# A change to a kernel

A Trainium2 kernel in raw Bass. Each change is traced through the code before it is run; then its result is given, and at the end why.

## The inputs

From the reference program:

~~~python
kernel_name = 'mk_adaln_ffn_d4_seqx_r8_746b77'
~~~

The reference program's inputs, by name, type and shape:

~~~text
x: float32 [64, 32, 512]
itok_B_8_3872: int32 [64]
itok_B_1_14: int32 [64]
itok_B_0_7: int32 [64]
itok_B_9_3973: int32 [64]
L0_cond_log_dt: float32 [32]
L0_cond_C: float32 [32, 64, 2]
L0_cond_log_A_real: float32 [32, 64]
L0_cond_A_imag: float32 [32, 64]
L0_cond_D: float32 [32]
L0_ffn_weight_fp8: float8_e4m3fn [512, 512]
L0_ffn_weight_scale: float32 [1]
L1_cond_weight: float32 [16, 512, 512]
L1_ffn_w1: float32 [1376, 512]
L1_ffn_w2: float32 [1376, 512]
L1_ffn_w3: float32 [512, 1376]
L2_cond_W: float32 [512, 512]
L2_cond_Wr: float32 [8, 512]
L2_cond_A: float32 [8, 16, 512]
L2_cond_B: float32 [8, 512, 16]
L2_ffn_Wq: float32 [64, 512]
L2_ffn_Wr: float32 [48, 64]
L2_ffn_aux_keys: float32 [128, 64]
L2_ffn_aux_values: float32 [128, 512]
L2_ffn_Wvd: float32 [32, 512]
L2_ffn_Wvu: float32 [512, 32]
L2_ffn_Wu1: float32 [128, 512]
L2_ffn_bu1: float32 [128]
L2_ffn_Wu2: float32 [1, 128]
L2_ffn_bu2: float32 [1]
L2_ffn_gate_w1: float32 []
L2_ffn_gate_bias: float32 []
L2_ffn_log_rel: float32 [128]
L3_cond_conv_w: float32 [1, 1, 5]
L3_ffn_W: float32 [512, 512]
L3_ffn_b: float32 [512]
L3_ffn_A: float32 [512, 32]
L3_ffn_Bmat: float32 [32, 512]
L3_ffn_LiMEs: float32 [8, 32]
~~~

## The kernel

This version passes the check below. Parts that the changes do not touch are left out, as marked.

~~~python
import numpy as np
import concourse.bass as bass
from concourse import mybir
from contextlib import ExitStack
f32 = mybir.dt.float32
f16 = mybir.dt.float16
bf16 = mybir.dt.bfloat16
i32 = mybir.dt.int32
u8 = mybir.dt.uint8
u16 = mybir.dt.uint16
ALU = mybir.AluOpType
ACT = mybir.ActivationFunctionType
AX = mybir.AxisListType
P = 128
NB, S, D = 64, 32, 512
TOK = NB * S
DC = D // P
TB = 4
TW = TOK // TB
NT = TW // P
TT = TOK // P
MODES = 64
LA, LC = 16, 32
PAD = P
KROW = PAD + D
GH = 2
HG = S // GH
ADAPT = 16
GB = 8
NGR = (NB + ADAPT * (GB - 1)) // GB
HID = 1376
HCH = [min(P, HID - P * c) for c in range((HID + P - 1) // P)]
NH = len(HCH)
E, R = 8, 16
BOT, RDIM, NSLOT, VB = 64, 48, 128, 32
RANK = 32
BLK = 64
HALF = 1408
SENT = 6
CMULT = 67
ANCH = TOK // 2
NF4 = np.array([-1.0, -0.6961928009986877, -0.5250730514526367, -0.39491748809814453, -0.28444138169288635,
                -0.18477343022823334, -0.09105003625154495, 0.0, 0.07958029955625534, 0.16093020141124725,
                0.24611230194568634, 0.33791524171829224, 0.44070982933044434, 0.5626170039176941,
                0.7229568362236023, 1.0], np.float32)
BOUNDS = ((NF4[:-1] + NF4[1:]) * np.float32(0.5)).astype(np.float32)
STEPS = (NF4[1:] - NF4[:-1]).astype(np.float32)
STEEP = 2.0 ** 40
ROUND = float(1.5 * 2 ** 23)
# ... lines 50 to 52 left out
TWO_PI = 2 * np.pi
PI_A = float(np.float32(6.28125))
PI_B = float(np.float32(np.round((TWO_PI - 6.28125) * 2 ** 21) / 2 ** 21))
PI_C = float(np.float32(TWO_PI - 6.28125 - PI_B))
C_ID = 0
C_MUL = C_ID + P
C_PH = C_MUL + CMULT
C_IOTA = C_PH + CMULT
C_L = C_IOTA + P
C_LREV = C_L + DC
C_PCOL = C_LREV + DC
C_BND = C_PCOL + 1
C_COLS = C_BND + len(BOUNDS)
# ... lines 66 to 83 left out
def build(nc, A, out):
    ctx = ExitStack()
    with ctx:
        def sb(name, shape, dt=f32):
            return ctx.enter_context(nc.sbuf_tensor(name, shape, dt))
        ps = ctx.enter_context(nc.psum_tensor("ps", [P, 8, 512], f32))
        kpad = nc.dram_tensor("kpad", [S, KROW], f32, kind="Internal")
        X = sb("X", [P, DC, TOK])
        Yp = sb("Yp", [P, DC * TOK + GB * S])
        Up = sb("Up", [P, DC, TOK + (GB - 1) * S])
        yf = Yp[:, 0:DC * TOK]
        Y = yf.rearrange("p (c n) -> p c n", c=DC)
        uf = Up[:, :, :].rearrange("p c n -> p (c n)")
        uc = uf[:, 0:DC * TOK].rearrange("p (c n) -> p c n", c=DC)
        T = sb("T", [P, 2, GH, D])
        tf = T[:, :, :, :].rearrange("p a b c -> p (a b c)")
# ... lines 100 to 108 left out
        raw = sb("raw", [P, 2, HALF])
        acc = sb("acc", [P, HALF])
        above = sb("above", [P, 2, HALF], bf16)
        amax = sb("amax", [P, 2, HALF // BLK])
        rmax = sb("rmax", [P, HALF // BLK])
        ang = w1f[:, 0:S * CMULT].rearrange("p (h m) -> p h m", h=S)
        dec = w1f[:, S * CMULT:2 * S * CMULT].rearrange("p (h m) -> p h m", h=S)
        turn = w2f[:, 0:S * CMULT].rearrange("p (h m) -> p h m", h=S)
        n0 = S * CMULT
# ... lines 118 to 129 left out
        leni = sb("leni", [P, 2, NB], i32)
        lenf = sb("lenf", [P, 2, NB])
        mnat = sb("mnat", [P, DC, NB])
        mrev = sb("mrev", [P, DC, NB])
        idc_i = sb("idc_i", [NB, 1], i32)
        idr_i = sb("idr_i", [NB, NB], i32)
        idc = sb("idc", [NB, 1])
# ... lines 137 to 144 left out
        order = sb("order", [1, NB + ADAPT + 1 + NGR], i32)
        WS = w3f[:, 0:2 * DC * D].rearrange("p (s c o) -> p s c o", s=2, c=DC)
# ... lines 147 to 180 left out
        def cut(n, parts=P):
            a = free[0]
            free[0] += n
            assert free[0] <= DC * TOK
            return uf[0:parts, a:a + n]
        def tiles(n, k, parts=P):
            return cut(n * k, parts).rearrange("p (t k) -> p t k", t=n)
# ... lines 188 to 197 left out
        PR = w1f[:, 0:TT * NSLOT].rearrange("p (t k) -> p t k", t=TT)
        oT = [w1f[:, 512 * i:512 * (i + 1)] for i in range(4)]
        PT = w1f[:, 2048:4096]
# ... lines 201 to 215 left out
        den = sb("den", [P, TT])
        gq = sb("gq", [P, 6, TT])
        s = {}
        for n in """g_u g_xs d_nrm m_ready m_used l_cst l_s4 l_w0 l_u l_x l_len l_ids l_kpad l_strip0 l_strip1 l_raw0 l_raw1 l_wa0 l_wa1 l_late l_prep l_l3w
                l_sml l_diag l_out0 l_out1 l_out2 l_out3
                v_step a_step d_ones d_mask g_mask d_ang a_ang d_pp p_k d_k d_w0 p_conv d_conv p_ffn0 d_x1
                d_oneh p_ord d_ord p_ad ad_out  d_dq p_qt a_qt p_gu a_silu d_h p_down d_x2
# ... lines 223 to 226 left out
            s[n] = ctx.enter_context(nc.semaphore(n))
        block = ctx.enter_context(nc.Block())
        UNITS = [(1, c) for c in range(NH)] + [(3, q) for q in range(4)]
        NU = len(UNITS)
        PARTS = 3 * NU
        LV = (len(NF4) - 1) // 3
        assert LV * 3 == len(BOUNDS)
        QB = np.cumsum([0] + [2 if k == 1 else (NH + 3) // 4 for k, _ in UNITS]).tolist()
        def unit_shape(u):
            return (HCH[UNITS[u][1]], 2 * D) if UNITS[u][0] == 1 else (P, HALF)
        def acc_of(u):
            return tf if u >= 5 and u % 2 else acc
        def banks_before(u):
            return QB[u] if u < 6 else QB[u - 1]
        def quant_dests(u):
            kind, c = UNITS[u]
            out_, n = [], QB[u]
            if kind == 1:
                h = HCH[c]
                for m, dst in enumerate((W1T, W2T)):
                    out_.append([(dst[:, :, c * P:c * P + h],
                                  ps[:, 6 + (n + m) % 2, :].rearrange("p (c h) -> p c h", c=DC)[:, :, 0:h])])
                return out_
            g, q = c // 2, c % 2
            rows = slice(g * 2 * P + q, (g + 1) * 2 * P, 2)
            for m, c0 in enumerate(range(0, NH, 4)):
                k = min(4, NH - c0)
                whole = sum(HCH[c0 + i] == P for i in range(k))
                src = ps[:, 6 + (n + m) % 2, :].rearrange("p (c r) -> p c r", c=4)
                pairs = [(W3T[:, c0:c0 + whole, rows], src[:, 0:whole, :])]
                if whole < k:
                    r = HCH[c0 + k - 1]
                    pairs.append((W3T[0:r, c0 + k - 1, rows], src[0:r, k - 1, :]))
                out_.append(pairs)
            return out_
        def tok(tb):
            return slice(tb * TW, (tb + 1) * TW)
        def tile(tb, t):
            return slice(tb * TW + t * P, tb * TW + (t + 1) * P)
        @block.sync
        def _(sp):
            sp.dma_start(cst[:, :], A["const"]).then_inc(s["l_cst"], 16)
            for half in range(2):
                r = slice(half * MODES, (half + 1) * MODES)
                sp.dma_start(sm[r, 1, :], A["log_A_real"]).then_inc(s["l_s4"], 16)
                sp.dma_start(sm[r, 2, :], A["A_imag"]).then_inc(s["l_s4"], 16)
                sp.dma_start(sm[r, 3, :], A["C_re"]).then_inc(s["l_s4"], 16)
                sp.dma_start(sm[r, 4, :], A["C_im"]).then_inc(s["l_s4"], 16)
            sp.dma_start(sm[:, 0, :], A["log_dt"].partition_broadcast(P)).then_inc(s["l_s4"], 16)
            sp.dma_start(sm[0:1, 5, :], A["Dskip"].partition_broadcast(1)).then_inc(s["l_s4"], 16)
            sp.dma_start(leni[:, 0, :], A["len0"].partition_broadcast(P)).then_inc(s["l_len"], 16)
            sp.dma_start(leni[:, 1, :], A["len3"].partition_broadcast(P)).then_inc(s["l_len"], 16)
            sp.dma_start(w0u, A["w0"].bitcast(u8).rearrange("(c p) o -> p c o", p=P)).then_inc(s["l_w0"], 16)
            sp.dma_start(wsc[:, :], A["w0scale"].partition_broadcast(P)).then_inc(s["l_w0"], 16)
            for c in range(DC):
                sp.dma_start(uc[:, c, :], A["xconv"][c]).then_inc(s["l_u"], 16)
            def load_unit(u):
                kind, c = UNITS[u]
                if u >= 2:
                    sp.wait_ge(s["m_ready"], 15 * (u - 1))
                    sp.wait_ge(s[f"l_raw{u % 2}"], 32 * (u // 2))
                slot = raw[:, u % 2, :]
                got = s[f"l_raw{u % 2}"]
                if kind == 1:
                    h = HCH[c]
                    sp.dma_start(slot[0:h, 0:D], A["w1"][c * P:c * P + h, :]).then_inc(got, 16)
                    sp.dma_start(slot[0:h, D:2 * D], A["w2"][c * P:c * P + h, :]).then_inc(got, 16)
                else:
                    g, q = c // 2, c % 2
                    o = q * (2 * HID - HALF)
                    for k in range(2):
                        cols = slice(k * HALF // 2, (k + 1) * HALF // 2)
                        sp.dma_start(slot[:, cols], A["w3"][g * P:(g + 1) * P, o + cols.start:o + cols.stop]
                                     ).then_inc(got, 16)
            load_unit(0)
            sp.wait_ge(s["d_k"], 1)
            kv = kpad.ap()
            sp.dma_start(kv[:, 0:PAD], zpad).then_inc(s["l_kpad"], 16)
            sp.dma_start(kv[:, PAD:KROW].rearrange("h (a c) -> a h c", a=LA), ksb).then_inc(s["l_kpad"], 16)
            sp.wait_ge(s["l_kpad"], 32)
            for g in range(HG):
                if g >= 2:
# ... lines 309 to 312 left out
                if g == 1:
                    sp.dma_start(X[:, :, :], A["xT"].rearrange("(c p) n -> p c n", p=P)).then_inc(s["l_x"], 16)
                    sp.wait_ge(s["d_w0"], 1)
                    load_unit(1)
                if g % 4 == 3:
                    load_unit(g // 4 + 2)
            for a in range(ADAPT):
                if a == 0:
                    sp.wait_ge(s["d_ord"], 1)
# ... lines 322 to 325 left out
                    sp.wait_ge(s[f"l_wa{a % 2}"], 16 * (a // 2))
                sp.dma_start(WS[:, a % 2, :, :], A["wa"][a].rearrange("(c p) o -> p c o", p=P)
                             ).then_inc(s[f"l_wa{a % 2}"], 16)
                if a % 3 == 2:
                    load_unit(6 + a // 3)
            for u in range(11, NU):
                load_unit(u)
            sp.wait_ge(s["m_ready"], 15 * NU)
            for dst, name in ((l2a, "l2a"), (l2u, "wu1"), (l2q, "wq"), (l3a, "l3a"), (wvd, "wvd")):
                sp.dma_start(dst, A[name].rearrange("(c p) o -> p c o", p=P)).then_inc(s["l_late"], 16)
            sp.dma_start(l2b, A["l2b"]).then_inc(s["l_late"], 16)
            sp.wait_ge(s["p_qt"], QB[NU])
            sp.dma_start(l2w, A["l2w"].rearrange("(c p) o -> p c o", p=P)).then_inc(s["l_late"], 16)
            sp.dma_start(avT, A["avT"].rearrange("(c p) o -> p c o", p=P)).then_inc(s["l_prep"], 16)
            sp.dma_start(wvu, A["wvu"]).then_inc(s["l_prep"], 16)
            sp.wait_ge(s["p_down"], TB * NH)
            sp.dma_start(bm, A["bmat"]).then_inc(s["l_prep"], 16)
            sp.dma_start(aT, A["l3aT"]).then_inc(s["l_prep"], 16)
            sp.dma_start(l3w, A["l3w"].rearrange("(c p) o -> p c o", p=P)).then_inc(s["l_l3w"], 16)
            sp.dma_start(diag, A["diag"]).then_inc(s["l_diag"], 16)
            for n in range(TB * DC):
                tb, oc = n // DC, n % DC
                sp.wait_ge(s["d_o"], n + 1)
                sp.dma_start(out[oc * P:(oc + 1) * P, tok(tb)], oT[n % 4]).then_inc(s[f"l_out{n % 4}"], 16)
            for i in range(4):
                sp.wait_ge(s[f"l_out{i}"], 16 * TB * DC // 4)
        @block.gpsimd
        def _(pool):
            pool.dma_start(idc_i[:, :], A["ids"].rearrange("(n a) -> n a", a=1)).then_inc(s["l_ids"], 16)
            pool.dma_start(idr_i[:, :], A["ids"].partition_broadcast(NB)).then_inc(s["l_ids"], 16)
            for dst, src in ((l2r[:, :, :], A["wr"].rearrange("(c p) o -> p c o", p=P)), (rq48[:, :], A["wrq"]),
                             (akT[0:BOT, :], A["akT"]),
# ... lines 358 to 366 left out
                             (lc_i[:, :], A["len3"].rearrange("(n a) -> n a", a=1))):
                pool.dma_start(dst, src).then_inc(s["l_sml"], 16)
            for q in range(4):
                src = A["lang"][q]
                pool.dma_start(lan_i[q * S:(q + 1) * S, :], src.partition_broadcast(S)).then_inc(s["l_sml"], 16)
            pool.wait_ge(s["d_mask"], 1)
            for c in range(DC):
                pool.wait_ge(s["l_u"], 16 * DC)
                v = uc[:, c, :].rearrange("p (h b) -> p h b", b=NB)
                nc.gpsimd.tensor_tensor(v, v, mrev[:, c:c + 1, :].to_broadcast([P, S, NB]), ALU.mult
                                        ).then_inc(s["g_u"], 1)
            pool.wait_ge(s["d_ord"], 1)
            pool.wait_ge(s["d_x1"], TB * DC)
            with pool.Fori(0, NB) as t:
                b = pool.value_load(order[0:1, bass.ds(t, 1)], min_val=0, max_val=NB - 1)
                pool.tensor_copy(Y[:, :, bass.ds(t * S, S)], X[:, :, bass.ds(b * S, S)]).then_inc(s["g_xs"], 1)
            nc.gpsimd.memset(Yp[:, DC * TOK:], 0.0).then_inc(s["g_xs"], GB)
            for tb in range(TB):
                pool.wait_ge(s["a_c2"], tb + 1)
                pool.wait_ge(s["p_c2"], tb + 1)
                nc.gpsimd.tensor_tensor(X[:, :, tok(tb)], X[:, :, tok(tb)], Y[:, :, tok(tb)], ALU.add
                                        ).then_inc(s["g_xc"], 1)
            pool.wait_ge(s["d_mx"], 1)
            nc.gpsimd.partition_all_reduce(gm4, mx4, P, bass.bass_isa.ReduceOp.absmax).then_inc(s["g_mx"], 1)
        NSML = 16 * 20
        @block.scalar
        def _(act):
# ... lines 394 to 397 left out
            def levels(k):
                u = k // 3
                h, w = unit_shape(u)
                act.wait_ge(s["d_nrm"], u + 1)
                for i in range(LV * (k % 3), LV * (k % 3 + 1)):
                    m = 15 * u + i
                    if m >= 2:
                        act.wait_ge(s["m_used"], m - 1)
                    nc.scalar.activation(above[0:h, m % 2, 0:w], raw[0:h, u % 2, 0:w], ACT.Relu,
                                         scale=STEEP, bias=cst[0:h, C_BND + i:C_BND + i + 1]).then_inc(s["m_ready"], 1)
            def evac_quant(u):
                for m, pairs in enumerate(quant_dests(u)):
                    act.wait_ge(s["p_qt"], QB[u] + m + 1)
                    for dst, src in pairs:
                        last = nc.scalar.activation(dst, src, ACT.Copy)
                    last.then_inc(s["a_qt"], 1)
            k = 0
            for g in range(HG):
                if g % 4 < 3:
                    levels(k)
                    if k % 3 == 0 and k:
                        evac_quant(k // 3 - 1)
                    k += 1
            for tb in range(3):
                levels(k)
                if k % 3 == 0:
                    evac_quant(k // 3 - 1)
                k += 1
            act.wait_ge(s["d_ord"], 1)
            act.sem_inc(s["ad_out"], 2)
            for a in range(ADAPT):
                if a < 15:
                    levels(k)
                    k += 1
                lo = act.value_load(order[0:1, NB + a:NB + a + 1], min_val=0, max_val=NGR)
                hi = act.value_load(order[0:1, NB + a + 1:NB + a + 2], min_val=0, max_val=NGR)
                with act.If(lo < hi), act.Fori(lo, hi) as g:
                    t = act.value_load(order[0:1, bass.ds(g + (NB + ADAPT + 1), 1)], min_val=0, max_val=NB - 1)
                    act.wait_ge(s["p_ad"], g + 2)
                    act.activation(Up[:, :, bass.ds(t * S, GB * S)],
                                   gslot[:, bass.ds(g % 2, 1), :, :].rearrange("p a c n -> p (a c) n"),
                                   ACT.Copy).then_inc(s["ad_out"], 1)
                if a % 3 == 0:
                    evac_quant(4 + a // 3)
            for n in range(TB * NH):
                h = HCH[n % NH]
                if n < NH:
                    levels(k)
                    if n % 3 == 0 and n:
                        evac_quant(k // 3 - 1)
                    k += 1
                act.wait_ge(s["p_gu"], n + 1)
                if n >= 2:
                    act.wait_ge(s["d_h"], n - 1)
                nc.scalar.activation(sg[n % 2][0:h, :], ps[0:h, n % 2, :], ACT.Silu).then_inc(s["a_silu"], 1)
                if n == NH - 1:
                    while k < PARTS:
                        levels(k)
                        if k % 3 == 0:
                            evac_quant(k // 3 - 1)
                        k += 1
                    evac_quant(NU - 1)
            act.wait_ge(s["p_prep"], 1)
            nc.scalar.activation(v1, ps[0:VB, 1, 0:NSLOT], ACT.Copy).then_inc(s["a_v1"], 1)
            nc.scalar.activation(rk[0:RDIM, :], ps[0:RDIM, 0, 0:NSLOT], ACT.Copy,
                                 scale=float(RDIM ** -0.5)).then_inc(s["prep_done"], 1)
            nc.scalar.activation(w16[:, :, E:2 * E], ps[:, 2, 0:DC * E].rearrange("p (c e) -> p c e", c=DC),
                                 ACT.Copy).then_inc(s["prep_done"], 1)
            act.wait_ge(s["p_v2"], 1)
            nc.scalar.activation(v2, ps[:, 3, :], ACT.Copy).then_inc(s["prep_done"], 1)
            for tb in range(TB):
                act.wait_ge(s["p_ha"], tb + 1)
                if tb:
                    act.wait_ge(s["d_hg"], tb)
                nc.scalar.activation(ha, ps[:, 0, :], ACT.Copy).then_inc(s["a_ha"], 1)
                act.wait_ge(s["d_gl"], tb + 1)
                nc.scalar.activation(ge, ge, ACT.Exp).then_inc(s["a_ge"], 1)
# ... lines 475 to 514 left out
        def _(pe):
            def mm(o, l, r, start, stop, **kw):
                return nc.tensor.matmul(o, l, r, start=start, stop=stop, **kw)
# ... lines 518 to 527 left out
            def turn_unit(u):
                kind, c = UNITS[u]
                pe.wait_ge(s["d_dq"], u + 1)
                n = QB[u]
                acc = acc_of(u)
                groups = []
                if kind == 1:
                    h = HCH[c]
                    for m in range(2):
                        groups.append([(ps[:, 6 + (n + m) % 2, k * P:k * P + h],
                                        acc[0:h, m * D + k * P:m * D + (k + 1) * P], h) for k in range(DC)])
                else:
                    o = (c % 2) * (HALF - HID)
                    for m, c0 in enumerate(range(0, NH, 4)):
                        groups.append([(ps[0:HCH[i], 6 + (n + m) % 2, (i - c0) * P:(i - c0 + 1) * P],
                                        acc[:, o + i * P:o + i * P + HCH[i]], P) for i in range(c0, min(c0 + 4, NH))])
                for m, group in enumerate(groups):
                    if n + m >= 2:
                        pe.wait_ge(s["a_qt"], n + m - 1)
                    else:
                        pe.wait_ge(s["d_k"], 1)
                    for dst, src, h in group:
                        last = nc.tensor.transpose(dst, src, ident[0:h, 0:h])
                    last.then_inc(s["p_qt"], 1)
            pe.wait_ge(s["g_u"], DC)
            for g in range(HG):
                pe.wait_ge(s[f"l_strip{g % 2}"], 16 * (g // 2 + 1))
# ... lines 555 to 561 left out
                            last = mm(ps[:, g % 4, o:o + NB], T[:, g % 2, k, (lb - jb) * P:(lb - jb + 1) * P],
                                      uc[:, jb, h * NB:(h + 1) * NB], jb == 0, jb == lb)
                last.then_inc(s["p_conv"], 1)
                if g % 4 == 3:
                    turn_unit(g // 4)
            pe.wait_ge(s["d_conv"], HG)
            pe.wait_ge(s["d_w0"], 1)
            pe.wait_ge(s["d_ord"], 1)
# ... lines 570 to 573 left out
                for c in range(DC):
                    last = mm(ps[:, 4 + n % 2, :], w0[:, c, oc * P:(oc + 1) * P], Y[:, c, tok(tb)], c == 0, c == DC - 1)
                last.then_inc(s["p_ffn0"], 1)
            turn_unit(4)
            pe.wait_ge(s["ad_out"], 2)
            pe.sem_inc(s["p_ad"], 1)
            for a in range(ADAPT):
# ... lines 581 to 583 left out
                with pe.If(lo < hi), pe.Fori(lo, hi) as g:
                    t = pe.value_load(order[0:1, bass.ds(g + (NB + ADAPT + 1), 1)], min_val=0, max_val=NB - 1)
                    pe.wait_ge(s["ad_out"], g + 1)
                    pe.wait_ge(s["g_xs"], t + GB)
                    for oc in range(DC):
                        for c in range(DC):
                            last = mm(gslot[:, bass.ds(g % 2, 1), oc, :].rearrange("p a n -> p (a n)"),
                                      WS[:, a % 2, c, oc * P:(oc + 1) * P],
                                      Yp[:, bass.ds(t * S + c * TOK, GB * S)], c == 0, c == DC - 1)
                    last.then_inc(s["p_ad"], 1)
                if a % 3 == 0 and a:
                    turn_unit(4 + a // 3)
            pe.wait_ge(s["ad_out"], hi + 2)
            def up(n):
                tb, c, h = n // NH, n % NH, HCH[n % NH]
                if n < NH:
                    pe.wait_ge(s["a_qt"], QB[n + 1])
                if n >= 2:
                    pe.wait_ge(s["d_h"], n - 1)
                for w, bk in ((W1T, n % 2), (W2T, 2 + n % 2)):
                    for k in range(DC):
                        last = mm(ps[0:h, bk, :], w[:, k, c * P:c * P + h], Up[:, k, tok(tb)], k == 0, k == DC - 1)
                last.then_inc(s["p_gu"], 1)
            def down(n):
                tb, c, h = n // NH, n % NH, HCH[n % NH]
                pe.wait_ge(s["d_h"], n + 1)
                if c == 0 and tb:
                    pe.wait_ge(s["d_x2"], tb * (TW // S))
                for oc in range(DC):
                    last = mm(ps[:, 4 + oc, :], W3T[0:h, c, oc * P:(oc + 1) * P], hs[0:h, c, :], c == 0, c == NH - 1)
                last.then_inc(s["p_down"], 1)
            for n in range(NH):
                up(n)
                if n % 3 == 0 and n:
                    turn_unit(9 + n // 3)
            turn_unit(13)
            turn_unit(14)
            pe.wait_ge(s["a_qt"], QB[NU])
            for n in range(TB * NH):
                down(n)
                if n + NH < TB * NH:
                    up(n + NH)
            pe.wait_ge(s["l_sml"], NSML)
            pe.wait_ge(s["l_prep"], 64)
            pe.wait_ge(s["l_late"], 16 * 7)
            pe.wait_ge(s["a_silu"], TB * NH)
            pe.wait_ge(s["d_h"], TB * NH)
# ... lines 631 to 637 left out
            mm(ps[:, 3, :], v1, wvu, True, True).then_inc(s["p_v2"], 1)
            pe.wait_ge(s["prep_done"], 4)
            for tb in range(TB):
                pe.wait_ge(s["d_x2"], NB)
                if tb:
                    pe.wait_ge(s["a_pr"], NT * tb)
                    pe.wait_ge(s["a_rq"], tb)
# ... lines 645 to 746 left out
        def _(dve):
            V = nc.vector
            count = [0]
            def link(ins):
                count[0] += 1
                ins.then_inc(s["v_step"], 1)
                dve.wait_ge(s["v_step"], count[0])
            def tt(o, a, b, op):
                link(V.tensor_tensor(o, a, b, op))
            def ts(o, a, x, y, op0, op1):
                link(V.tensor_scalar(o, a, x, y, op0, op1))
            def stt(o, a, x, b, op0, op1):
                link(V.scalar_tensor_tensor(out=o, in0=a, scalar=x, in1=b, op0=op0, op1=op1))
# ... lines 760 to 839 left out
            def cmul(xr, xi, ar, ai, br, bi):
                tt(t1, ar, br, ALU.mult)
                tt(t2, ai, bi, ALU.mult)
                tt(xr, t1, t2, ALU.subtract)
                tt(t1, ar, bi, ALU.mult)
                tt(t2, ai, br, ALU.mult)
                tt(xi, t1, t2, ALU.add)
# ... lines 847 to 885 left out
            def start_unit(u):
                h, w = unit_shape(u)
                nb = w // BLK
                dve.wait_ge(s[f"l_raw{u % 2}"], 32 * (u // 2 + 1))
                r = raw[0:h, u % 2, 0:w].rearrange("p (n k) -> p n k", k=BLK)
                am_ = amax[0:h, u % 2, 0:nb]
                link(V.tensor_reduce(am_, r, AX.X, ALU.max, apply_absolute_value=True))
                link(V.tensor_scalar(rmax[0:h, 0:nb], am_, 0.0, None, ALU.is_equal))
                tt(rmax[0:h, 0:nb], rmax[0:h, 0:nb], am_, ALU.add)
                link(V.reciprocal(rmax[0:h, 0:nb], rmax[0:h, 0:nb]))
                V.tensor_tensor(r, r, rmax[0:h, 0:nb].unsqueeze(2).to_broadcast([h, nb, BLK]), ALU.mult
                                ).then_inc(s["d_nrm"], 1)
                dve.wait_ge(s["d_nrm"], u + 1)
            def levels(k):
                u = k // 3
                h, w = unit_shape(u)
                ac = acc_of(u)[0:h, 0:w]
                if k % 3 == 0 and u:
                    dve.wait_ge(s["p_qt"], banks_before(u))
                if k % 3 == 1 and u + 1 < NU:
                    start_unit(u + 1)
                for i in range(LV * (k % 3), LV * (k % 3 + 1)):
                    m = 15 * u + i
                    dve.wait_ge(s["m_ready"], m + 1)
                    src = above[0:h, m % 2, 0:w]
                    if i == 0:
                        V.tensor_scalar(ac, src, float(STEPS[0]), float(NF4[0]), ALU.min, ALU.add
                                        ).then_inc(s["m_used"], 1)
                    else:
                        V.scalar_tensor_tensor(out=ac, in0=src, scalar=float(STEPS[i]), in1=ac,
                                               op0=ALU.min, op1=ALU.add).then_inc(s["m_used"], 1)
                    dve.wait_ge(s["m_used"], m + 1)
                if k % 3 == 2:
                    nb = w // BLK
                    acb = ac.rearrange("p (n k) -> p n k", k=BLK)
                    V.tensor_tensor(acb, acb, amax[0:h, u % 2, 0:nb].unsqueeze(2).to_broadcast([h, nb, BLK]), ALU.mult
                                    ).then_inc(s["d_dq"], 1)
                    dve.wait_ge(s["d_dq"], u + 1)
            def conv_out(g):
                dve.wait_ge(s["p_conv"], g + 1)
                V.tensor_tensor(Y.rearrange("p c (b s) -> p c s b", s=S)[:, :, g * GH:(g + 1) * GH, :],
                                ps[:, g % 4, :].rearrange("p (c k b) -> p c k b", c=DC, k=GH),
                                mnat[:, :, :].unsqueeze(2).to_broadcast([P, DC, GH, NB]), ALU.mult
                                ).then_inc(s["d_conv"], 1)
            k = 0
            start_unit(0)
            for g in range(HG):
                if g % 4 < 3:
                    levels(k)
                    k += 1
                conv_out(g)
            dve.wait_ge(s["l_x"], 16)
            for n in range(TB * DC):
                tb, oc = n // DC, n % DC
                if oc == 0 and tb < 3:
                    levels(k)
                    k += 1
                dve.wait_ge(s["p_ffn0"], n + 1)
                V.scalar_tensor_tensor(out=X[:, oc, tok(tb)], in0=ps[:, 4 + n % 2, :], scalar=wsc[:, 0:1],
                                       in1=X[:, oc, tok(tb)], op0=ALU.mult, op1=ALU.add).then_inc(s["d_x1"], 1)
            dve.wait_ge(s["d_conv"], HG)
            for c in range(DC):
                link(V.tensor_scalar(mnat[:, c, :], lenf[:, 1, :], cst[:, C_L + c:C_L + c + 1], None, ALU.is_gt))
            for a in range(ADAPT):
                if a < 15:
                    levels(k)
                    k += 1
            dve.wait_ge(s["l_sml"], NSML)
            link(V.tensor_copy(lan[:, :], lan_i[:, :]))
            tt(lbias[:, :, :], cst[:, C_IOTA:C_IOTA + E].unsqueeze(1).to_broadcast([P, TT, E]),
# ... lines 956 to 959 left out
            def hidden(n):
                h = HCH[n % NH]
                dve.wait_ge(s["a_silu"], n + 1)
                if n >= NH:
                    dve.wait_ge(s["p_down"], n - NH + 1)
                V.tensor_tensor(hs[0:h, n % NH, :], sg[n % 2][0:h, :], ps[0:h, 2 + n % 2, :], ALU.mult
                                ).then_inc(s["d_h"], 1)
            for n in range(NH):
                levels(k)
                k += 1
                hidden(n)
            while k < PARTS:
                levels(k)
                k += 1
            for n in range(TB * NH):
                if n + NH < TB * NH:
                    hidden(n + NH)
                if n % NH == NH - 1:
                    tb = n // NH
                    dve.wait_ge(s["p_down"], n + 1)
                    with dve.Fori(0, TW // S) as t:
                        b = dve.value_load(order[0:1, bass.ds(t + tb * (TW // S), 1)], min_val=0, max_val=NB - 1)
                        dve.tensor_tensor(X[:, :, bass.ds(b * S, S)], X[:, :, bass.ds(b * S, S)],
                                          ps[:, 4:8, bass.ds(t * S, S)], ALU.add).then_inc(s["d_x2"], 1)
            dve.wait_ge(s["p_down"], TB * NH)
            for i in range(SENT):
                link(V.memset(repl[:, :, 2 + i:3 + i], -1e30 * (i + 1)))
                link(V.memset(vals[:, :, E + i:E + i + 1], -1e30 * (i + 1)))
            link(V.memset(rqT[:, :], 1.0))
            link(V.memset(qT[BOT:BOT + 1, :], 1.0))
            dve.wait_ge(s["l_l3w"], 16)
            link(V.tensor_copy(w16[:, :, 0:E], l3w[:, :, 0:E]))
            dve.wait_ge(s["p_prep"], 1)
            V.tensor_scalar(akT[0:BOT, :], akT[0:BOT, :], float(BOT ** -0.5), None, ALU.mult).then_inc(s["prep_done"], 1)
            for tb in range(TB):
                dve.wait_ge(s["p_lg"], tb + 1)
# ... lines 996 to 1121 left out
def kernel(**inputs):
# ... lines 1123 to 1154 left out
    for name, a in lay.items():
        a = _np.ascontiguousarray(a)
        arrays[f"in_{name}"] = a
        A[name] = nc.dram_tensor(f"in_{name}", a.shape, _mybir.dt.from_np(a.dtype), kind="ExternalInput").ap()
    out = nc.dram_tensor("out_T", (D, TOK), f32, kind="ExternalOutput").ap()
# ... lines 1160 to 1163 left out
~~~

## The check

Each version is built for the chip and then run in the instruction-level simulator with its race detector on. The run must end, and the outputs must be finite and agree with the reference within bounds. A version can fail by a data race, a semaphore race, a deadlock, NaN or inf, wrong values, a read of memory that it has not written, or a refusal by the build. The simulator fills memory that was never written with NaN and refuses most reads of bytes that still belong to an earlier tile. The race detector takes semaphore waits and drains, with what follows from them, as order. Queue order serves between TensorE's matmuls and transposes, except in the row-tile case below; on another engine it does not order a compute instruction's write after an earlier compute instruction's read, whatever the distance. It also counts as data races, when nothing orders them, two engines on one PSUM bank and 32-partition quadrant, reads included; two matmuls from different row tiles of one tiling mode into one bank and quadrant; and two Pool instructions in which different Q7 cores both read or both write the same 16 partitions, the cores being counted from each operand's start partition. A wait on an engine's compute instruction covers its earlier compute instructions. Most reads of SBUF or PSUM bytes last written under another tensor's name are refused, padding included.

## Change 1, to the kernel above

~~~diff
--- before.py
+++ after.py
@@ -111,6 +111,8 @@
         above = sb("above", [P, 2, HALF], bf16)
         amax = sb("amax", [P, 2, HALF // BLK])
         rmax = sb("rmax", [P, HALF // BLK])
+        mrev = sb("mrev", [P, DC, NB])
+        lstep = mrev[:, :, :].rearrange("p c b -> p (c b)")
         ang = w1f[:, 0:S * CMULT].rearrange("p (h m) -> p h m", h=S)
         dec = w1f[:, S * CMULT:2 * S * CMULT].rearrange("p (h m) -> p h m", h=S)
         turn = w2f[:, 0:S * CMULT].rearrange("p (h m) -> p h m", h=S)
@@ -130,7 +132,6 @@
         leni = sb("leni", [P, 2, NB], i32)
         lenf = sb("lenf", [P, 2, NB])
         mnat = sb("mnat", [P, DC, NB])
-        mrev = sb("mrev", [P, DC, NB])
         idc_i = sb("idc_i", [NB, 1], i32)
         idr_i = sb("idr_i", [NB, NB], i32)
         idc = sb("idc", [NB, 1])
@@ -216,7 +217,7 @@
         den = sb("den", [P, TT])
         gq = sb("gq", [P, 6, TT])
         s = {}
-        for n in """g_u g_xs d_nrm m_ready m_used l_cst l_s4 l_w0 l_u l_x l_len l_ids l_kpad l_strip0 l_strip1 l_raw0 l_raw1 l_wa0 l_wa1 l_late l_prep l_l3w
+        for n in """g_u g_xs d_nrm m_ready m_used g_used g_step a_fo g_x2 l_cst l_s4 l_w0 l_u l_x l_len l_ids l_kpad l_strip0 l_strip1 l_raw0 l_raw1 l_wa0 l_wa1 l_late l_prep l_l3w
                 l_sml l_diag l_out0 l_out1 l_out2 l_out3
                 v_step a_step d_ones d_mask g_mask d_ang a_ang d_pp p_k d_k d_w0 p_conv d_conv p_ffn0 d_x1
                 d_oneh p_ord d_ord p_ad ad_out  d_dq p_qt a_qt p_gu a_silu d_h p_down d_x2
@@ -232,12 +233,39 @@
         LV = (len(NF4) - 1) // 3
         assert LV * 3 == len(BOUNDS)
         QB = np.cumsum([0] + [2 if k == 1 else (NH + 3) // 4 for k, _ in UNITS]).tolist()
+        K_CONV = np.cumsum([2 if g in (7, 15) else 1 for g in range(HG)]).tolist()
+        K_FFN0 = (K_CONV[-1] + np.cumsum([2, 1, 2, 1])).tolist()
+        K_AD = [min(K_FFN0[-1] + a + 1, 39) for a in range(ADAPT)]
+        K_UP = [max(39, min(39 + n, PARTS)) for n in range(NH)]
+        assert K_UP[-1] == PARTS and K_AD[-1] == 39
+        W3_FIRST = NH
+        def shared(k):
+            return k < K_FFN0[-1] or k >= K_AD[8]
+        def split_cols(k):
+            w = unit_shape(k // 3)[1]
+            return w - w * 3 // 16 // 32 * 32 if shared(k) else w
+        def parts_of(K, i, first=0):
+            return range(K[i - 1] if i else first, K[i])
+        def units_between(a, b):
+            return [u for u in range(NU) if a < 3 * u + 3 <= b]
+        def turns_conv(g):
+            if g == 0:
+                return []
+            return units_between(K_CONV[g - 2] if g >= 2 else 0, K_CONV[g - 1]) + (
+                units_between(K_CONV[g - 1], K_CONV[g]) if g == HG - 1 else [])
+        def turns_ffn0(tb):
+            return units_between(K_FFN0[tb - 1] if tb else K_CONV[-1], K_FFN0[tb])
+        def turns_ad(a):
+            if a == 0:
+                return []
+            return [u for u in units_between(K_AD[a - 2] if a >= 2 else K_FFN0[-1], K_AD[a - 1]) if u < W3_FIRST]
+        TURN_UP = {0: [W3_FIRST + 1], 5: [W3_FIRST + 2], 8: [W3_FIRST + 3]}
         def unit_shape(u):
             return (HCH[UNITS[u][1]], 2 * D) if UNITS[u][0] == 1 else (P, HALF)
         def acc_of(u):
-            return tf if u >= 5 and u % 2 else acc
+            return tf if u >= 7 and u % 2 else acc
         def banks_before(u):
-            return QB[u] if u < 6 else QB[u - 1]
+            return QB[u] if u < 7 else QB[u - 1]
         def quant_dests(u):
             kind, c = UNITS[u]
             out_, n = [], QB[u]
@@ -259,6 +287,8 @@
                     pairs.append((W3T[0:r, c0 + k - 1, rows], src[0:r, k - 1, :]))
                 out_.append(pairs)
             return out_
+        def g_levels(m):
+            return sum(shared(i // LV) for i in range(m + 1))
         def tok(tb):
             return slice(tb * TW, (tb + 1) * TW)
         def tile(tb, t):
@@ -284,6 +314,8 @@
                 kind, c = UNITS[u]
                 if u >= 2:
                     sp.wait_ge(s["m_ready"], 15 * (u - 1))
+                    if g_levels(15 * (u - 1) - 1):
+                        sp.wait_ge(s["g_used"], g_levels(15 * (u - 1) - 1))
                     sp.wait_ge(s[f"l_raw{u % 2}"], 32 * (u // 2))
                 slot = raw[:, u % 2, :]
                 got = s[f"l_raw{u % 2}"]
@@ -314,8 +346,12 @@
                     sp.dma_start(X[:, :, :], A["xT"].rearrange("(c p) n -> p c n", p=P)).then_inc(s["l_x"], 16)
                     sp.wait_ge(s["d_w0"], 1)
                     load_unit(1)
-                if g % 4 == 3:
-                    load_unit(g // 4 + 2)
+                for u in units_between(K_CONV[g - 2] if g >= 2 else 0, K_CONV[g - 1]) if g else []:
+                    load_unit(u + 2)
+            for u in units_between(K_CONV[-2], K_CONV[-1]):
+                load_unit(u + 2)
+            for u in units_between(K_CONV[-1], K_FFN0[-2]):
+                load_unit(u + 2)
             for a in range(ADAPT):
                 if a == 0:
                     sp.wait_ge(s["d_ord"], 1)
@@ -326,10 +362,14 @@
                     sp.wait_ge(s[f"l_wa{a % 2}"], 16 * (a // 2))
                 sp.dma_start(WS[:, a % 2, :, :], A["wa"][a].rearrange("(c p) o -> p c o", p=P)
                              ).then_inc(s[f"l_wa{a % 2}"], 16)
-                if a % 3 == 2:
-                    load_unit(6 + a // 3)
-            for u in range(11, NU):
-                load_unit(u)
+                if a == 1:
+                    for u in units_between(K_FFN0[-2], K_FFN0[-1]):
+                        load_unit(u + 2)
+                if a >= 2:
+                    for u in units_between(K_AD[a - 3] if a >= 3 else K_FFN0[-1], K_AD[a - 2]):
+                        load_unit(u + 2)
+            for u in units_between(K_AD[-3], K_AD[-1]):
+                load_unit(u + 2)
             sp.wait_ge(s["m_ready"], 15 * NU)
             for dst, name in ((l2a, "l2a"), (l2u, "wu1"), (l2q, "wq"), (l3a, "l3a"), (wvd, "wvd")):
                 sp.dma_start(dst, A[name].rearrange("(c p) o -> p c o", p=P)).then_inc(s["l_late"], 16)
@@ -339,6 +379,8 @@
             sp.dma_start(avT, A["avT"].rearrange("(c p) o -> p c o", p=P)).then_inc(s["l_prep"], 16)
             sp.dma_start(wvu, A["wvu"]).then_inc(s["l_prep"], 16)
             sp.wait_ge(s["p_down"], TB * NH)
+            sp.wait_ge(s["d_x2"], NB // 8)
+            sp.wait_ge(s["g_x2"], NB - NB // 8)
             sp.dma_start(bm, A["bmat"]).then_inc(s["l_prep"], 16)
             sp.dma_start(aT, A["l3aT"]).then_inc(s["l_prep"], 16)
             sp.dma_start(l3w, A["l3w"].rearrange("(c p) o -> p c o", p=P)).then_inc(s["l_l3w"], 16)
@@ -375,12 +417,50 @@
                 v = uc[:, c, :].rearrange("p (h b) -> p h b", b=NB)
                 nc.gpsimd.tensor_tensor(v, v, mrev[:, c:c + 1, :].to_broadcast([P, S, NB]), ALU.mult
                                         ).then_inc(s["g_u"], 1)
+            count = [0]
+            def link(ins):
+                count[0] += 1
+                ins.then_inc(s["g_step"], 1)
+                pool.wait_ge(s["g_step"], count[0])
+            def levels(k):
+                u = k // 3
+                h, w = unit_shape(u)
+                w0_ = split_cols(k)
+                if w0_ == w:
+                    return
+                ac = acc_of(u)[0:h, w0_:w]
+                pool.wait_ge(s["d_nrm"], u + 1)
+                if k % 3 == 0 and u:
+                    pool.wait_ge(s["p_qt"], banks_before(u))
+                elif k % 3 and not shared(k - 1):
+                    pool.wait_ge(s["m_used"], LV * k)
+                for i in range(LV * (k % 3), LV * (k % 3 + 1)):
+                    dst = lstep[0:h, 0:w - w0_] if i else ac
+                    link(nc.gpsimd.tensor_scalar(dst, raw[0:h, u % 2, w0_:w], float(BOUNDS[i]), float(STEPS[i]),
+                                                 ALU.is_gt, ALU.mult))
+                    if i:
+                        last = nc.gpsimd.tensor_tensor(ac, ac, dst, ALU.add)
+                    else:
+                        last = nc.gpsimd.tensor_scalar(ac, ac, float(NF4[0]), None, ALU.add)
+                    last.then_inc(s["g_used"], 1)
+                    pool.wait_ge(s["g_used"], g_levels(15 * u + i))
+            for k in range(K_FFN0[-1]):
+                levels(k)
             pool.wait_ge(s["d_ord"], 1)
             pool.wait_ge(s["d_x1"], TB * DC)
             with pool.Fori(0, NB) as t:
                 b = pool.value_load(order[0:1, bass.ds(t, 1)], min_val=0, max_val=NB - 1)
                 pool.tensor_copy(Y[:, :, bass.ds(t * S, S)], X[:, :, bass.ds(b * S, S)]).then_inc(s["g_xs"], 1)
             nc.gpsimd.memset(Yp[:, DC * TOK:], 0.0).then_inc(s["g_xs"], GB)
+            for k in range(K_FFN0[-1], PARTS):
+                levels(k)
+            for tb in range(TB):
+                pool.wait_ge(s["a_fo"], tb + 1)
+                n_ = TW // S if tb < TB - 1 else TW // S // 2
+                with pool.Fori(0, n_) as t:
+                    b = pool.value_load(order[0:1, bass.ds(t + tb * (TW // S), 1)], min_val=0, max_val=NB - 1)
+                    pool.tensor_tensor(X[:, :, bass.ds(b * S, S)], X[:, :, bass.ds(b * S, S)],
+                                       Up[:, :, bass.ds(t * S + tb * TW, S)], ALU.add).then_inc(s["g_x2"], 1)
             for tb in range(TB):
                 pool.wait_ge(s["a_c2"], tb + 1)
                 pool.wait_ge(s["p_c2"], tb + 1)
@@ -403,7 +483,7 @@
                     m = 15 * u + i
                     if m >= 2:
                         act.wait_ge(s["m_used"], m - 1)
-                    nc.scalar.activation(above[0:h, m % 2, 0:w], raw[0:h, u % 2, 0:w], ACT.Relu,
+                    nc.scalar.activation(above[0:h, m % 2, 0:split_cols(k)], raw[0:h, u % 2, 0:split_cols(k)], ACT.Relu,
                                          scale=STEEP, bias=cst[0:h, C_BND + i:C_BND + i + 1]).then_inc(s["m_ready"], 1)
             def evac_quant(u):
                 for m, pairs in enumerate(quant_dests(u)):
@@ -411,24 +491,18 @@
                     for dst, src in pairs:
                         last = nc.scalar.activation(dst, src, ACT.Copy)
                     last.then_inc(s["a_qt"], 1)
-            k = 0
-            for g in range(HG):
-                if g % 4 < 3:
-                    levels(k)
-                    if k % 3 == 0 and k:
-                        evac_quant(k // 3 - 1)
-                    k += 1
-            for tb in range(3):
+            def step(k):
                 levels(k)
-                if k % 3 == 0:
+                if k % 3 == 0 and k:
                     evac_quant(k // 3 - 1)
-                k += 1
+            for k in range(K_FFN0[-1]):
+                step(k)
+            evac_quant(K_FFN0[-1] // 3 - 1)
             act.wait_ge(s["d_ord"], 1)
             act.sem_inc(s["ad_out"], 2)
             for a in range(ADAPT):
-                if a < 15:
+                for k in parts_of(K_AD, a, K_FFN0[-1]):
                     levels(k)
-                    k += 1
                 lo = act.value_load(order[0:1, NB + a:NB + a + 1], min_val=0, max_val=NGR)
                 hi = act.value_load(order[0:1, NB + a + 1:NB + a + 2], min_val=0, max_val=NGR)
                 with act.If(lo < hi), act.Fori(lo, hi) as g:
@@ -437,26 +511,27 @@
                     act.activation(Up[:, :, bass.ds(t * S, GB * S)],
                                    gslot[:, bass.ds(g % 2, 1), :, :].rearrange("p a c n -> p (a c) n"),
                                    ACT.Copy).then_inc(s["ad_out"], 1)
-                if a % 3 == 0:
-                    evac_quant(4 + a // 3)
+                for u in turns_ad(a):
+                    evac_quant(u)
+            evac_quant(W3_FIRST)
+            def layer1_out(tb):
+                act.wait_ge(s["p_down"], (tb + 1) * NH)
+                nc.scalar.activation(Up[:, :, tok(tb)], ps[:, 4:8, :], ACT.Copy).then_inc(s["a_fo"], 1)
             for n in range(TB * NH):
                 h = HCH[n % NH]
                 if n < NH:
-                    levels(k)
-                    if n % 3 == 0 and n:
-                        evac_quant(k // 3 - 1)
-                    k += 1
+                    for k in parts_of(K_UP, n, K_AD[-1]):
+                        levels(k)
+                if n >= 2 * NH and n % NH == NH - 1:
+                    layer1_out(n // NH - 2)
                 act.wait_ge(s["p_gu"], n + 1)
                 if n >= 2:
                     act.wait_ge(s["d_h"], n - 1)
                 nc.scalar.activation(sg[n % 2][0:h, :], ps[0:h, n % 2, :], ACT.Silu).then_inc(s["a_silu"], 1)
-                if n == NH - 1:
-                    while k < PARTS:
-                        levels(k)
-                        if k % 3 == 0:
-                            evac_quant(k // 3 - 1)
-                        k += 1
-                    evac_quant(NU - 1)
+                if n in TURN_UP:
+                    evac_quant(TURN_UP[n][0])
+            layer1_out(TB - 2)
+            layer1_out(TB - 1)
             act.wait_ge(s["p_prep"], 1)
             nc.scalar.activation(v1, ps[0:VB, 1, 0:NSLOT], ACT.Copy).then_inc(s["a_v1"], 1)
             nc.scalar.activation(rk[0:RDIM, :], ps[0:RDIM, 0, 0:NSLOT], ACT.Copy,
@@ -562,8 +637,8 @@
                             last = mm(ps[:, g % 4, o:o + NB], T[:, g % 2, k, (lb - jb) * P:(lb - jb + 1) * P],
                                       uc[:, jb, h * NB:(h + 1) * NB], jb == 0, jb == lb)
                 last.then_inc(s["p_conv"], 1)
-                if g % 4 == 3:
-                    turn_unit(g // 4)
+                for u in turns_conv(g):
+                    turn_unit(u)
             pe.wait_ge(s["d_conv"], HG)
             pe.wait_ge(s["d_w0"], 1)
             pe.wait_ge(s["d_ord"], 1)
@@ -574,7 +649,9 @@
                 for c in range(DC):
                     last = mm(ps[:, 4 + n % 2, :], w0[:, c, oc * P:(oc + 1) * P], Y[:, c, tok(tb)], c == 0, c == DC - 1)
                 last.then_inc(s["p_ffn0"], 1)
-            turn_unit(4)
+                if oc == DC - 1:
+                    for u in turns_ffn0(tb):
+                        turn_unit(u)
             pe.wait_ge(s["ad_out"], 2)
             pe.sem_inc(s["p_ad"], 1)
             for a in range(ADAPT):
@@ -591,8 +668,8 @@
                                       WS[:, a % 2, c, oc * P:(oc + 1) * P],
                                       Yp[:, bass.ds(t * S + c * TOK, GB * S)], c == 0, c == DC - 1)
                     last.then_inc(s["p_ad"], 1)
-                if a % 3 == 0 and a:
-                    turn_unit(4 + a // 3)
+                for u in turns_ad(a):
+                    turn_unit(u)
             pe.wait_ge(s["ad_out"], hi + 2)
             def up(n):
                 tb, c, h = n // NH, n % NH, HCH[n % NH]
@@ -608,16 +685,15 @@
                 tb, c, h = n // NH, n % NH, HCH[n % NH]
                 pe.wait_ge(s["d_h"], n + 1)
                 if c == 0 and tb:
-                    pe.wait_ge(s["d_x2"], tb * (TW // S))
+                    pe.wait_ge(s["a_fo"], tb)
                 for oc in range(DC):
                     last = mm(ps[:, 4 + oc, :], W3T[0:h, c, oc * P:(oc + 1) * P], hs[0:h, c, :], c == 0, c == NH - 1)
                 last.then_inc(s["p_down"], 1)
+            turn_unit(W3_FIRST)
             for n in range(NH):
                 up(n)
-                if n % 3 == 0 and n:
-                    turn_unit(9 + n // 3)
-            turn_unit(13)
-            turn_unit(14)
+                for u in TURN_UP.get(n, []):
+                    turn_unit(u)
             pe.wait_ge(s["a_qt"], QB[NU])
             for n in range(TB * NH):
                 down(n)
@@ -638,7 +714,8 @@
             mm(ps[:, 3, :], v1, wvu, True, True).then_inc(s["p_v2"], 1)
             pe.wait_ge(s["prep_done"], 4)
             for tb in range(TB):
-                pe.wait_ge(s["d_x2"], NB)
+                pe.wait_ge(s["d_x2"], NB // 8)
+                pe.wait_ge(s["g_x2"], NB - NB // 8)
                 if tb:
                     pe.wait_ge(s["a_pr"], NT * tb)
                     pe.wait_ge(s["a_rq"], tb)
@@ -899,7 +976,9 @@
             def levels(k):
                 u = k // 3
                 h, w = unit_shape(u)
-                ac = acc_of(u)[0:h, 0:w]
+                ac = acc_of(u)[0:h, 0:split_cols(k)]
+                if k % 3 and k and shared(k - 1) and not shared(k):
+                    dve.wait_ge(s["g_used"], g_levels(LV * k - 1))
                 if k % 3 == 0 and u:
                     dve.wait_ge(s["p_qt"], banks_before(u))
                 if k % 3 == 1 and u + 1 < NU:
@@ -907,7 +986,7 @@
                 for i in range(LV * (k % 3), LV * (k % 3 + 1)):
                     m = 15 * u + i
                     dve.wait_ge(s["m_ready"], m + 1)
-                    src = above[0:h, m % 2, 0:w]
+                    src = above[0:h, m % 2, 0:split_cols(k)]
                     if i == 0:
                         V.tensor_scalar(ac, src, float(STEPS[0]), float(NF4[0]), ALU.min, ALU.add
                                         ).then_inc(s["m_used"], 1)
@@ -917,7 +996,9 @@
                     dve.wait_ge(s["m_used"], m + 1)
                 if k % 3 == 2:
                     nb = w // BLK
-                    acb = ac.rearrange("p (n k) -> p n k", k=BLK)
+                    if g_levels(LV * k + LV - 1):
+                        dve.wait_ge(s["g_used"], g_levels(LV * k + LV - 1))
+                    acb = acc_of(u)[0:h, 0:w].rearrange("p (n k) -> p n k", k=BLK)
                     V.tensor_tensor(acb, acb, amax[0:h, u % 2, 0:nb].unsqueeze(2).to_broadcast([h, nb, BLK]), ALU.mult
                                     ).then_inc(s["d_dq"], 1)
                     dve.wait_ge(s["d_dq"], u + 1)
@@ -927,19 +1008,17 @@
                                 ps[:, g % 4, :].rearrange("p (c k b) -> p c k b", c=DC, k=GH),
                                 mnat[:, :, :].unsqueeze(2).to_broadcast([P, DC, GH, NB]), ALU.mult
                                 ).then_inc(s["d_conv"], 1)
-            k = 0
             start_unit(0)
             for g in range(HG):
-                if g % 4 < 3:
+                for k in parts_of(K_CONV, g):
                     levels(k)
-                    k += 1
                 conv_out(g)
             dve.wait_ge(s["l_x"], 16)
             for n in range(TB * DC):
                 tb, oc = n // DC, n % DC
-                if oc == 0 and tb < 3:
-                    levels(k)
-                    k += 1
+                if oc == 0:
+                    for k in parts_of(K_FFN0, tb, K_CONV[-1]):
+                        levels(k)
                 dve.wait_ge(s["p_ffn0"], n + 1)
                 V.scalar_tensor_tensor(out=X[:, oc, tok(tb)], in0=ps[:, 4 + n % 2, :], scalar=wsc[:, 0:1],
                                        in1=X[:, oc, tok(tb)], op0=ALU.mult, op1=ALU.add).then_inc(s["d_x1"], 1)
@@ -947,9 +1026,8 @@
             for c in range(DC):
                 link(V.tensor_scalar(mnat[:, c, :], lenf[:, 1, :], cst[:, C_L + c:C_L + c + 1], None, ALU.is_gt))
             for a in range(ADAPT):
-                if a < 15:
+                for k in parts_of(K_AD, a, K_FFN0[-1]):
                     levels(k)
-                    k += 1
             dve.wait_ge(s["l_sml"], NSML)
             link(V.tensor_copy(lan[:, :], lan_i[:, :]))
             tt(lbias[:, :, :], cst[:, C_IOTA:C_IOTA + E].unsqueeze(1).to_broadcast([P, TT, E]),
@@ -965,23 +1043,19 @@
                 V.tensor_tensor(hs[0:h, n % NH, :], sg[n % 2][0:h, :], ps[0:h, 2 + n % 2, :], ALU.mult
                                 ).then_inc(s["d_h"], 1)
             for n in range(NH):
-                levels(k)
-                k += 1
+                for k in parts_of(K_UP, n, K_AD[-1]):
+                    levels(k)
                 hidden(n)
-            while k < PARTS:
-                levels(k)
-                k += 1
             for n in range(TB * NH):
                 if n + NH < TB * NH:
                     hidden(n + NH)
-                if n % NH == NH - 1:
-                    tb = n // NH
-                    dve.wait_ge(s["p_down"], n + 1)
-                    with dve.Fori(0, TW // S) as t:
-                        b = dve.value_load(order[0:1, bass.ds(t + tb * (TW // S), 1)], min_val=0, max_val=NB - 1)
-                        dve.tensor_tensor(X[:, :, bass.ds(b * S, S)], X[:, :, bass.ds(b * S, S)],
-                                          ps[:, 4:8, bass.ds(t * S, S)], ALU.add).then_inc(s["d_x2"], 1)
-            dve.wait_ge(s["p_down"], TB * NH)
+            dve.wait_ge(s["a_fo"], TB)
+            with dve.Fori(NB - NB // 8, NB) as t:
+                b = dve.value_load(order[0:1, bass.ds(t, 1)], min_val=0, max_val=NB - 1)
+                dve.tensor_tensor(X[:, :, bass.ds(b * S, S)], X[:, :, bass.ds(b * S, S)],
+                                  Up[:, :, bass.ds(t * S, S)], ALU.add).then_inc(s["d_x2"], 1)
+            dve.wait_ge(s["g_x2"], NB - NB // 8)
+            dve.wait_ge(s["d_x2"], NB // 8)
             for i in range(SENT):
                 link(V.memset(repl[:, :, 2 + i:3 + i], -1e30 * (i + 1)))
                 link(V.memset(vals[:, :, E + i:E + i + 1], -1e30 * (i + 1)))
~~~

### Trace

1. Hunks in order.
 - `mrev` is allocated earlier, and `lstep` is a [P, 256] view of it.
 - New semaphores are `g_used`, `g_step`, `a_fo` and `g_x2`.
 - New schedule tables are `K_CONV`, `K_FFN0`, `K_AD`, `K_UP`, `TURN_UP`, and `acc_of` switches to `tf` from u = 7.
 - SP `load_unit` also waits on `g_used`, and the load positions move. SP waits on `d_x2` and `g_x2` before `bm`.
 - Pool gains `levels` (the right-hand columns of raw and acc) and scatter adds from `Up`.
 - ACT handles narrower `above`, moves its evacuations, and gains `layer1_out` (PSUM banks 4 to 7 into `Up`, `a_fo`).
 - PE has moved `turn_unit` calls, and `down` waits on `a_fo` instead of `d_x2`.
 - DVE has narrower levels, waits on `g_used`, and does the last eighth of the scatter from `Up`.

2. Constants: NH = 11, NU = 15, PARTS = 45, LV = 5. `K_CONV` = 1..7, 9, 10..16, 18. `K_FFN0` = 20, 21, 23, 24. `K_AD` = 25..39, 39. `K_UP` = 39, 40, ..., 45 at n = 6, then 45. `shared(k)` holds for k < 24 and k >= 33, which are the boundaries of units 8 and 11, so no unit is half shared.

3. Does `lstep` have room? w = 1024 gives 192 columns and w = 1408 gives 256, and `lstep` has DC*NB = 256. It fits. Pool's earlier mask multiply reads `mrev`. The i = 0 compare writes acc and is linked on `g_step`, and that wait covers the earlier Pool reads before i = 1 writes `lstep`. The DVE lines that write `mrev` are left out, but Pool has waited on `d_mask`.

4. Do the Pool and DVE columns of acc collide? DVE writes 0:832 (or 0:1152) and Pool writes the rest. The joint multiply by `amax` follows `dve.wait_ge(s["g_used"], g_levels(LV * k + LV - 1))`: at k = 2 this is 15, which Pool posts after unit 0. Pool operands are SBUF, with immediates as scalars, so they are legal.

5. Is `tf` free for unit 7? `banks_before(7)` = QB[6] = 12, so unit 5 must be turned. `turns_conv(15)` gives `units_between(16, 18)` = [5], after the last convolution matmul. The `p_qt` wait covers all reads of `T`. Unit 8 waits for unit 6 on acc, and unit 9 for unit 7 on `tf`.

6. Loads on SP: unit 2 at g = 3, 3 at g = 6, 4 at g = 8, 5 at g = 11, 6 at g = 14, then 7 and 8. Unit 9 comes at a = 1, 10 at a = 4, 11 at a = 7, 12 at a = 10, 13 at a = 13, and 14 after the loop. Each is loaded once. `load_unit(2)` waits `m_ready` 15 and `g_used` 15, so both readers of the raw slot have finished.

7. Can the conversion stall? Unit 0 is turned after conv 3, while DVE `levels(3)` waits `p_qt` 2 before `conv_out(3)`, and conv 3 does not need `conv_out(3)`. In the middle, unit 2 is turned after conv 8, which needs only earlier outputs. In the adapter loop unit 8 is turned at a = 3, 9 at a = 6 and 10 at a = 9, with ACT evacuating at the same a. Load 10 at a = 4 needs, beside the waits in `load_unit`, at most PE's earlier adapter work (the exact wait is left out). No cycle appears here.

8. `W3T` lies over `WS`. `turn_unit(W3_FIRST)` comes after the adapter loop, and `evac_quant(W3_FIRST)` waits for its `p_qt`, so the `WS` matmuls are complete. Unit 12 is turned after up(0) and evacuated after silu 0. Its third group needs `a_qt` 26, which that evacuation's first group supplies. Units 13 and 14 have finished at n = 3 and n = 6, ahead of their turns at 5 and 8.

9. Now the new output hand-over. PE runs up(0..10), then `for n in range(TB * NH)`: `down(n)`, then `up(n + NH)`. After down(0) comes up(11), and after down(10) comes up(21). At that point `p_down` = 11 and `p_gu` = 22. The next is down(11): c = 0, tb = 1, so `pe.wait_ge(s["a_fo"], tb)` needs `a_fo` >= 1.

10. Who raises `a_fo`? Only `layer1_out`. Inside the ACT loop it runs under `if n >= 2 * NH and n % NH == NH - 1`. With NH = 11 that is n >= 22 and n % 11 = 10: n = 32 first, giving `layer1_out(0)`, then n = 43, giving `layer1_out(1)`. The other two calls follow the loop.

11. Can ACT reach n = 32? At n = 21, `act.wait_ge(s["p_gu"], 22)` is met by up(21). At n = 22 the condition fails, since 22 % 11 = 0, and ACT waits `p_gu` >= 23. That increment comes from up(22), which PE issues only after down(11). PE stands at down(11) for `a_fo` 1, which ACT would raise ten iterations later. The count stays at 22 and `a_fo` at 0.

12. Could another engine break this? DVE hidden(22) waits `a_silu` 23, so it stops as well. Pool waits `a_fo` 1 in its scatter, and SP waits `p_down` 44. Nothing else increments `p_gu` or `a_fo`. The queues of PE and ACT execute their waits in program order, so the cycle closes on every schedule.

13. Remaining places, briefly. `layer1_out(tb)` overwrites `Up` of block tb after `p_down` (tb+1)*11, when up for that block has been read. Pool adds 16+16+16+8 = 56 = NB - NB//8 blocks and DVE adds t = 56..63, so the counts agree with the final waits and the token blocks are disjoint. These lines would be sound if reached.

14. Weighing: the conversion split, the slots and the accumulators close on printed waits. The one fault is the cycle between PE at down(11) and ACT at n = 22, certain and independent of data. No earlier race was found in the printed lines. The forecast is that the run stops in a deadlock in layer 1's gated part, at the start of the second token block.

Verdict before the run: it deadlocks (chance of passing: 2 in 100).

### Result

The version failed with a data race.

~~~text
RaceCondition: Single-core race (core 0)
WRITE(raw) without proper synchronization with prior op READ(raw) which is Pool instruction #455, but this WRITE is only synchronized with Pool instructions through #426. The current op is SDMA packets on HWDGE queue of SP (qSPDynamicHW) engines 0,1,2,3,4,5,6,7,8,9,10,11,12,13,14,15 (#89 on engine 0).
Prior Instruction I-1276 :  PL TensorScalarPtr wait:S[g_used]>=179 out=[dt.float32@mrev_set:[[256, 128], [1, 256]]] in=[dt.float32@raw_set+1152:[[2816, 128], [1, 256]], 0.8614784479141235, 0.2770431637763977] op0=AluOpType.is_gt reverse0=False op1=AluOpType.mult reverse1=False apply_transpose=False is_tensor_scalar_addr=False is_scalar_tensor_tensor=False is_tensor_tensor_scan=False negate_second_output=False  update:S[g_step]++1
Current Instruction I-396 :  SP DMACopy out=[dt.float32@raw_set+1024:[[2816, 128], [1, 512]]] in=[dt.float32@in_l2b_set:[[512, 128], [1, 512]]] queue=qSPDynamicHW mode=Copy oob_is_err=True cce_op=AluOpType.bypass single_packet=False ant_dge_precooked=True  update:S[l_late]+=16
~~~

## Trying a fix

The write is SP's load of `l2b` into `raw`, columns 1024 to 1535; the read is Pool's last compare, columns 1152:1408, bounds 0.8615 and 0.2770, after `g_used` 179. Before the late loads SP waits only for `m_ready` 225, which counts ACT. Change 1 added Pool as a second reader and guarded `load_unit`, but not this reuse. Thirty-six shared parts of five levels make 180, so SP needs `g_used` 180 there. The race stopped the run before the cycle of steps 9 to 12, which is real: `layer1_out(0)` must precede ACT's wait for `p_gu` 23. Testing `n % NH == 0` puts blocks 0 and 1 at n = 22 and 33.

~~~diff
--- before.py
+++ after.py
@@ -372,4 +372,5 @@
                 load_unit(u + 2)
             sp.wait_ge(s["m_ready"], 15 * NU)
+            sp.wait_ge(s["g_used"], g_levels(15 * NU - 1))
             for dst, name in ((l2a, "l2a"), (l2u, "wu1"), (l2q, "wq"), (l3a, "l3a"), (wvd, "wvd")):
                 sp.dma_start(dst, A[name].rearrange("(c p) o -> p c o", p=P)).then_inc(s["l_late"], 16)
@@ -523,5 +524,5 @@
                     for k in parts_of(K_UP, n, K_AD[-1]):
                         levels(k)
-                if n >= 2 * NH and n % NH == NH - 1:
+                if n >= 2 * NH and n % NH == 0:
                     layer1_out(n // NH - 2)
                 act.wait_ge(s["p_gu"], n + 1)
~~~

`g_used` ends at exactly 180, and Pool's last levels need no late load, so the SP wait is reachable and covers every Pool read of `raw`. At n = 22 ACT needs `p_down` 11, already issued before down(11); n = 33 needs 22 likewise, and the calls after the loop serve blocks 2 and 3. The main risk is left-out scratch placed in `Up`, which Pool and DVE now read later than before. Passing is more likely than not. Chance of passing: 66 in 100.

The patched version passed the check.

Before the run, 0.2770 was called a bound; it is the step, the operand of the multiply, and only 0.8615 is a bound. The run confirms that both hunks together pass; neither was tested alone, and the patched version was not run on a chip. The patch cures the race and, by the code, the cycle. SP's late loads give up overlap with Pool's last levels. A wait for `g_step` 180 would also cover the compares that read `raw`.

## Why change 1 failed

In the passing kernel the level reads of `raw` were ACT's alone, so ACT's `m_ready` protected its reuse.

The deciding rule, in the Trainium skill's architecture overview, is that engines synchronize only through semaphores. A count posted by one engine covers another engine's reads only as far as waits behind that count reach them. Behind `m_ready` 225, ACT has waited for DVE's `m_used` 223, and DVE had waited for `g_used` 165 before unit 13's multiply. Nothing there covers Pool's reads in unit 14, and the message names the last of them. On a chip the DMA could overwrite values that Pool still needs, a real hazard (not run).

The trace in hindsight. Step 6 is right about `load_unit`, where it closed with "both readers of the raw slot have finished", but it stopped there and never asked who next writes `raw` after the last load. Step 14 then said "No earlier race was found". Its claims that the slots close on printed waits and that the cycle is the one fault were false, and so the forecast of a deadlock named the wrong failure. The unchanged context line `sp.wait_ge(s["m_ready"], 15 * NU)` had no `g_used` partner. It stands next to the edited load lines, and that asymmetry was visible. That `l2b` lies in `raw` was not: its definition is left out, and only the message shows it.

The cycle of steps 9 to 12 recounts correctly. No run shows it, because the race is met first: ACT posts the last `m_ready` at n = 6. The patched version does not have this cycle.

To carry over. When a change gives a buffer a second reader on another engine, list every later writer of those bytes, including reuse after the last load under another name, and check that each is ordered after the new reader's last read of them, by a wait of its own or through waits of other engines. A certain deadlock late in the program does not excuse leaving the earlier waits unchecked.
